# A change to a kernel

A Trainium2 kernel in raw Bass. Each change is traced through the code before it is run; then its result is given, and at the end why.

## The inputs

From the reference program:

~~~python
kernel_name = 'mk_perceiver_d2_seqx_r4_52f1ef'
~~~

The reference program's inputs, by name, type and shape:

~~~text
x: float32 [8, 64, 256]
ctx_1024: float32 [8, 1024, 256]
mask_BxSxS2_bk0: bool [8, 64, 1024]
L0_xattn_Wq: float32 [256, 256]
L0_xattn_Wkv: float32 [512, 256]
L0_xattn_Wo: float32 [256, 256]
L0_xattn_nbias: float32 [1]
L0_attn_W_B: float32 [256, 256]
L0_attn_b_B: float32 [256]
L0_attn_W_C: float32 [256, 256]
L0_attn_b_C: float32 [256]
L0_attn_W_dt1: float32 [256, 64]
L0_attn_b_dt1: float32 [64]
L0_attn_W_dt2: float32 [64, 256]
L0_attn_b_dt2: float32 [256]
L0_attn_omega_base: float32 [256]
L0_attn_D: float32 [256]
L0_attn_W_out: float32 [256, 256]
L0_attn_b_out: float32 [256]
L0_ffn_q_w: float32 [256, 256]
L0_ffn_q_b: float32 [256]
L0_ffn_k_w: float32 [256, 128]
L0_ffn_k_b: float32 [128]
L0_ffn_v_w: float32 [256, 128]
L0_ffn_v_b: float32 [128]
L0_ffn_o_w: float32 [256, 256]
L0_ffn_o_b: float32 [256]
L0_ffn_router_w: float32 [256, 8]
L0_ffn_router_b: float32 [8]
L0_ffn_w1: float32 [8, 256, 512]
L0_ffn_b1: float32 [8, 512]
L0_ffn_w2: float32 [8, 512, 256]
L0_ffn_b2: float32 [8, 256]
L1_xattn_w_q: float32 [256, 1024]
L1_xattn_w_k: float32 [256, 1024]
L1_xattn_w_v: float32 [256, 1024]
L1_xattn_w_o: float32 [1024, 256]
L1_attn_Wq: float32 [256, 512]
L1_attn_bq: float32 [512]
L1_attn_Wk: float32 [256, 512]
L1_attn_bk: float32 [512]
L1_attn_Wv: float32 [256, 512]
L1_attn_bv: float32 [512]
L1_attn_Wo: float32 [512, 256]
L1_attn_bo: float32 [256]
L1_attn_alpha: float32 [8, 64]
L1_attn_aug_param: float32 [1, 8, 64]
L1_attn_ln_scale: float32 [256]
L1_attn_ln_bias: float32 [256]
L1_ffn_Wg: float32 [256, 8]
L1_ffn_bg: float32 [8]
L1_ffn_W1: float32 [8, 256, 1024]
L1_ffn_b1: float32 [8, 1024]
L1_ffn_W2: float32 [8, 1024, 256]
L1_ffn_b2: float32 [8, 256]
~~~

## The kernel

This version passes the check below. Parts that the changes do not touch are left out, as marked.

~~~python
import concourse.bass as bass
from concourse import mybir
from contextlib import ExitStack
F32 = mybir.dt.float32
F32R = mybir.dt.float32r
BF16 = mybir.dt.bfloat16
U8 = mybir.dt.uint8
ALU = mybir.AluOpType
ACT = mybir.ActivationFunctionType
AX = mybir.AxisListType.X
P = 128
B, T, D = 8, 64, 256
NT = B * T
TT = NT // P
DC = D // P
S = 1024
# ... lines 17 to 20 left out
def bc(ap, axis, n):
    v = ap.unsqueeze(axis)
    shape = list(v.shape)
    shape[axis] = n
    return v.broadcast_to(shape)
# ... lines 26 to 35 left out
    def step(ins, wait=True):
        count[0] += 1
        ins.then_inc(sem, 1)
        if wait:
            engine.wait_ge(sem, count[0])
    return step
class Core:
    def __init__(self, nc, ctx):
# ... lines 44 to 48 left out
        self.stats = self.sb("stats", [P, TT, 6])
        self.meanvar = self.sb("meanvar", [P, TT, 2])
        self.vareps = self.sb("vareps", [P, TT])
        self.std = self.sb("std", [P, TT])
        self.rstd = self.sb("rstd", [P, TT])
# ... lines 54 to 56 left out
    def sb(self, name, shape, dt=F32, ctx=None):
        return (ctx or self.ctx).enter_context(self.nc.sbuf_tensor(name, shape, dt))
    def sem(self, name):
        s = self.nc.alloc_semaphore(name=name)
        self.sems.append(s)
        return s
# ... lines 63 to 71 left out
    def bank(self, i):
        return self.ps[i // 2][:, 512 * (i % 2):512 * (i % 2) + 512]
class Norm:
    def __init__(self, core, tag):
        self.c = core
        self.var = core.sem(tag + "_ln_var")
        self.std = core.sem(tag + "_ln_std")
        self.xn = core.sem(tag + "_xn_ready")
        self.xnT_psum = core.sem(tag + "_xnT_psum")
        self.xnT = core.sem(tag + "_xnT_ready")
    def vector_stats(self, step, src):
        c, nc = self.c, self.c.nc
        for j in range(TT):
            step(nc.vector.bn_stats(c.stats[:, j, :], src[:, j, :]), j == TT - 1)
        for j in range(TT):
            step(nc.vector.bn_aggr(c.meanvar[:, j, :], c.stats[:, j, :]), j == TT - 1)
    def vector_norm(self, eng, step, src, dst, eps, ready):
# ... lines 89 to 102 stand in the diff
        self.vector_transposed(eng)
    def vector_transposed(self, eng):
        c, nc = self.c, self.c.nc
        eng.wait_ge(self.xnT_psum, TT)
        nc.vector.tensor_copy(c.xnT[:, 1, :], c.bank(1)).then_inc(self.xnT, 1)
    def scalar_std(self, eng):
        c, nc = self.c, self.c.nc
        eng.wait_ge(self.var, 1)
        nc.scalar.activation(c.std[:], c.vareps[:], ACT.Sqrt).then_inc(self.std, 1)
    def scalar(self, eng):
        c, nc = self.c, self.c.nc
        self.scalar_std(eng)
        self.scalar_transposed(eng)
    def scalar_transposed(self, eng):
        c, nc = self.c, self.c.nc
        eng.wait_ge(self.xnT_psum, TT)
        nc.scalar.copy(c.xnT[:, 0, :], c.bank(0)).then_inc(self.xnT, 1)
    def tensor(self, eng, warm=12):
        c, nc = self.c, self.c.nc
        c.warm(7, warm)
        for j in range(TT):
            eng.wait_ge(self.xn, j + 1)
            for k in range(DC):
                last = nc.tensor.transpose(c.bank(k)[:, j * P:(j + 1) * P], c.xn[:, j, k * P:(k + 1) * P],
                                           c.ident[:])
            last.then_inc(self.xnT_psum, 1)
        eng.wait_ge(self.xnT, DC)
def product3(nc, out, a, b, start, stop, skip=False):
    for n, (i, j) in enumerate(((0, 0), (0, 1), (1, 0))):
        last = nc.tensor.matmul(out, a[i], b[j], start=start and n == 0, stop=stop and n == 2,
                                skip_group_check=skip)
    return last
def xattn0(core, x_d, ctxT_d, maskT_d, wqT_d, wkvT_d, woT_d, nbias_d):
    nc = core.nc
    H, HD = 16, 16
    HC = P // HD
# ... lines 139 to 143 left out
    with ExitStack() as ctx:
        sb = lambda name, shape, dt=F32: core.sb("a_" + name, shape, dt, ctx)
        sem = lambda name: core.sem("a_" + name)
# ... lines 147 to 149 left out
        wo = sb("wo", [P, 4, D])
# ... lines 151 to 155 left out
        v = [sb(f"v{i}", [P, KT, H, 2 * HD]) for i in range(2)]
# ... lines 157 to 165 left out
        u = sb("u", [P, NU, H * T])
        pr = sb("pr", [P, NP, H * T])
        num, den = sb("num", [P, 4, T]), sb("den", [P, 4, T])
        oT = sb("oT", [P, 4, B, T])
        x_in, wkv_in, w_in, const = sem("x_in"), sem("wkv_in"), sem("w_in"), sem("const")
# ... lines 171 to 177 left out
        s_psum, u_ready, p_ready, pv = sem("s_psum"), sem("u_ready"), sem("p_ready"), sem("pv")
        num_ready, den_psum, wo_in = sem("num_ready"), sem("den_psum"), sem("wo_in")
        v_ones, wo_zero, ident_ready = sem("v_ones"), sem("wo_zero"), sem("ident_ready")
        o_ready, y_psum, x_out = sem("o_ready"), sem("y_psum"), sem("x_out")
        norm = Norm(core, "a")
# ... lines 183 to 185 left out
        def _(sp):
# ... lines 187 to 198 left out
            for j in range(4):
                sp.dma_start(wo[32 * j:32 * j + HD, :, :], woT_d[HD * j:HD * j + HD, :].rearrange(
# ... lines 201 to 209 left out
        def _(pool):
# ... lines 211 to 216 left out
            step(g.affine_select(out=headmask[:], in_=headmask[:], compare_op=ALU.is_ge, fill=0.0,
                                 base=0, pattern=[[-HD, HC]], channel_multiplier=1))
            step(g.affine_select(out=headmask[:], in_=headmask[:], compare_op=ALU.is_ge, fill=0.0,
                                 base=HD - 1, pattern=[[HD, HC]], channel_multiplier=-1))
            step(g.tensor_tensor(halfmask[:], headmask[:, 0:HC // 2], headmask[:, HC // 2:HC], ALU.add))
            g.tensor_tensor(pairmask[:], halfmask[:, 0:2], halfmask[:, 2:4], ALU.add).then_inc(const, 1)
            step(g.memset(spread[:], 0.0))
            g.affine_select(out=spread[:], in_=spread[:], compare_op=ALU.not_equal, fill=1.0, base=-HD,
                            pattern=[[-32, 4], [0, 32]], channel_multiplier=1).then_inc(const, 1)
            g.memset(wo[:], 0.0).then_inc(wo_zero, 1)
            for i in range(2):
                g.memset(v[i][:, :, :, HD:2 * HD], 1.0).then_inc(v_ones, 1)
        @block.scalar
        def _(act):
            A = nc.scalar
            def split(b, c):
# ... lines 233 to 235 left out
                A.copy(ctx_hi[b % 2][:, c, :], ctxT[:, c, :]).then_inc(hi_ready, 1)
            def queries(b):
                if b >= 2:
                    act.wait_ge(s_psum, KT * (b - 1))
                for g in range(HR):
                    A.activation(qd[b % 2][:, :, g, :], qT[:, :, b * T:(b + 1) * T], ACT.Copy,
                                 scale=pairmask[:, g:g + 1]).then_inc(qd_ready, 1)
            def evict(b, n):
                act.wait_ge(kv_psum, PIECES * b + n + 1)
                bank = core.bank(4 + n % 2)
                if n < 4:
                    c, h = n % 2, n // 2
                    if b >= 2:
                        act.wait_ge(s_psum, KT * (b - 1))
                    A.copy(kT[b % 2][:, c, 512 * h:512 * h + 512], bank).then_inc(kv_ready, 1)
                else:
                    if b >= 2:
                        act.wait_ge(pv, KT * (b - 1))
                    A.copy(v[b % 2][:, 2 * (n - 4):2 * (n - 4) + 2, :, 0:HD],
                           bank.rearrange("p (k h d) -> p k h d", k=2, h=H)).then_inc(kv_ready, 1)
            def numerators(b):
                act.wait_ge(pv, KT * (b + 1))
                if b >= 1:
                    act.wait_ge(o_ready, b)
                A.copy(num[:], core.bank(6 + b % 2)[:, 0:256].rearrange("p (h t) -> p h t", t=T)
                       ).then_inc(num_ready, 1)
            def squares(n):
# ... lines 263 to 265 left out
                A.activation(pr[:, n % NP, :], u[:, n % NU, :], ACT.Square, bias=nb[:],
                             scale=HD ** -0.5).then_inc(p_ready, 1)
            act.wait_ge(wkv_in, 16)
            A.copy(wkv_hi[:], wkv[:]).then_inc(w_hi, 1)
# ... lines 270 to 282 left out
            for c in range(DC):
                act.wait_ge(q_psum, c + 1)
                A.copy(qT[:, c, :], core.bank(2 + c)).then_inc(q_ready, 1)
            act.wait_ge(const, 1)
# ... lines 287 to 308 left out
        def _(dve):
            V = nc.vector
            step = stepper(dve, dve_step)
            def remainder(b, c):
                dve.wait_ge(hi_ready, DC * b + c + 1)
                V.tensor_tensor(ctx_lo[b % 2][:, c, :], ctxT[:, c, :], ctx_hi[b % 2][:, c, :].bitcast(F32),
                                ALU.subtract).then_inc(lo_ready, 1)
            def limits(b):
                dve.wait_ge(mask_in, 16 * b + 16)
                V.tensor_scalar(big[:], mask_u8[:], -BIG, BIG, ALU.mult, ALU.add).then_inc(mask_read, 1)
                dve.wait_ge(mask_read, b + 1)
                V.tensor_scalar(cap[b % 2][:], bc(big[:], 2, DC * HR), floor[:], None, ALU.add).then_inc(cap_ready, 1)
            def clamp(n):
                b, k = n // KT, n % KT
                dve.wait_ge(s_psum, 2 * (n // 2) + 2)
# ... lines 324 to 328 left out
                V.scalar_tensor_tensor(u[:, n % NU, :].rearrange("p (r w) -> p r w", r=RT),
                                       core.psum[:, 0:2048].rearrange("p (r w) -> p r w", r=RT)[:, :, side], floor[:],
                                       bc(cap[b % 2][:, k, :, :].rearrange("p h t -> p (h t)"), 1, RT), ALU.max,
                                       ALU.min).then_inc(u_ready, 1)
            def normalize(b):
# ... lines 334 to 337 left out
                V.tensor_tensor(oT[:, :, b, :], num[:], den[:], ALU.mult).then_inc(o_ready, 1)
            dve.wait_ge(w_hi, 1)
            V.tensor_tensor(wkv_lo[:], wkv[:], wkv_hi[:].bitcast(F32), ALU.subtract).then_inc(w_lo, 1)
# ... lines 341 to 365 left out
            for j in range(2):
                dve.wait_ge(y_psum, j + 1)
                V.tensor_tensor(x[:, 2 * j:2 * j + 2, :], x[:, 2 * j:2 * j + 2, :],
                                core.bank(4 + j).rearrange("p (j d) -> p j d", d=D), ALU.add).then_inc(x_out, 1)
        @block.tensor
        def _(pe):
# ... lines 372 to 433 left out
            def project(j):
                pe.wait_ge(o_ready, 2 * j + 2)
                for i in range(4):
                    last = t.matmul(core.bank(4 + j // 2)[:, D * (j % 2):D * (j % 2) + D],
                                    oT[:, i, 2 * j:2 * j + 2, :].rearrange("p b q -> p (b q)"), wo[:, i, :],
                                    start=i == 0, stop=i == 3)
                if j % 2:
                    last.then_inc(y_psum, 1)
# ... lines 442 to 488 left out
def memory0(core, a):
# ... lines 490 to 495 left out
    with ExitStack() as ctx:
        sb = lambda name, shape, dt=F32: core.sb("b_" + name, shape, dt, ctx)
        sem = lambda name: core.sem("b_" + name)
# ... lines 499 to 514 left out
        dt_in, e_in, b_in, c_in, o_in = sem("dt_in"), sem("e_in"), sem("b_in"), sem("c_in"), sem("o_in")
        rows_in = sem("rows_in")
        const, rows_ready, pool_step, dve_step = sem("const"), sem("rows_ready"), sem("pool_step"), sem("dve_step")
# ... lines 518 to 525 left out
        y_psum, base_ready, x_out = sem("y_psum"), sem("base_ready"), sem("x_out")
        norm = Norm(core, "b")
        x, xn, xnT = core.x, core.xn, core.xnT
        part = lambda v, h: v[:, 2 * h:2 * h + 2, :]
        sums = lambda i, h: core.bank(i + h).rearrange("p (j d) -> p j d", d=D)
# ... lines 531 to 564 left out
        def _(act):
# ... lines 566 to 575 left out
            for h in range(HALVES):
# ... lines 577 to 579 left out
                for i in range(len(factors)):
                    A.activation(part(square[i], h), part(ez, h), ACT.Square, bias=shift[:, i:i + 1],
                                 scale=gain).then_inc(square_ready, 1)
# ... lines 583 to 655 left out
        def _(pe):
# ... lines 657 to 662 left out
            def project(first, lhsT, w, j):
                for c in range(DC):
                    last = t.matmul(tile(first, j), lhsT[:, c, j * P:(j + 1) * P], w[:, c, :], start=False,
                                    stop=c == DC - 1, skip_group_check=True)
                return last
# ... lines 668 to 726 left out
        self.c, self.top, self.scale, self.tag = core, top, scale, tag
        sb = lambda name, shape: core.sb(tag + name, shape, F32, ctx)
# ... lines 729 to 735 left out
        sem = lambda name: core.sem(tag + "_gate_" + name)
        self.inn, self.const = sem("in"), sem("const")
        self.logits, self.shifted, self.exp = sem("logits"), sem("shifted"), sem("exp")
# ... lines 739 to 748 left out
        V = self.c.nc.vector
# ... lines 750 to 769 left out
        last = V.scalar_tensor_tensor(w[:], self.rank[:], float(self.top), p[:], ALU.is_lt, ALU.mult)
# ... lines 771 to 780 left out
        A = self.c.nc.scalar
# ... lines 782 to 791 left out
class Experts:
# ... lines 793 to 797 left out
        sb = lambda name, shape, dt=F32: core.sb(tag + name, shape, dt, ctx)
# ... lines 799 to 808 left out
        sem = lambda name: core.sem(tag + "_" + name)
# ... lines 810 to 820 left out
    def load(self, sp, e, i, w1_d, w2_d):
        rows = self.HF * P
        one = slice(e, e + 1) if isinstance(e, int) else bass.ds(e, 1)
        if i < 2:
            src = w1_d[one, :, i * rows:(i + 1) * rows].rearrange("o (c p) f -> (o p) c f", p=P)
            dst = self.w1[i]
        else:
            src = w2_d[one, (i - 2) * rows:(i - 1) * rows, :].rearrange("o (f p) d -> (o p) f d", p=P)
            dst = self.w2[i - 2]
# ... lines 830 to 871 left out
        A, NF = self.c.nc.scalar, self.NF
# ... lines 873 to 895 left out
        V, x = self.c.nc.vector, self.c.x
# ... lines 897 to 1011 left out
def ffn0(core, a):
    nc = core.nc
    H, HD = 16, 8
    HP = H // 2
    with ExitStack() as ctx:
        sem = lambda name: core.sem("c_" + name)
# ... lines 1018 to 1021 left out
        norm = Norm(core, "c")
        x, xn, xnT = core.x, core.xn, core.xnT
        with ExitStack() as inner:
            sb = lambda name, shape, dt=F32: core.sb("c_" + name, shape, dt, inner)
            wq, wk, wv = (sb(n, [P, DC, P]) for n in ("wq", "wk", "wv"))
            wo, bo = sb("wo", [P, D]), sb("bo", [P, DC])
# ... lines 1028 to 1036 left out
            w_in, const, pool_step, dve_step = sem("w_in"), sem("const"), sem("pool_step"), sem("dve_step")
            qk_psum, v_psum, qk_ready, kd_dve, kd_pool, vd_ready = (sem("qk_psum"), sem("v_psum"), sem("qk_ready"),
                                                                    sem("kd_dve"), sem("kd_pool"), sem("vd_ready"))
            s_psum, s_shifted, p_ready, pT_psum, pT_ready = (sem("s_psum"), sem("s_shifted"), sem("p_ready"),
                                                             sem("pT_psum"), sem("pT_ready"))
            o_psum, o_ready, oT_psum, oT_ready, m_psum = (sem("o_psum"), sem("o_ready"), sem("oT_psum"),
# ... lines 1043 to 1075 left out
            def _(act):
# ... lines 1077 to 1087 left out
                for j in range(TT):
# ... lines 1089 to 1091 left out
                    nc.scalar.activation(pr[:, j % 2, :, :], pr[:, j % 2, :, :], ACT.Exp,
                                         scale=HD ** -0.5).then_inc(p_ready, 1)
# ... lines 1094 to 1194 left out
def xattn1(core, a):
    nc = core.nc
    H, HD = 16, 64
    HP = H // 2
    NG = HP // 2
    x, xn, xnT = core.x, core.xn, core.xnT
    with ExitStack() as ctx:
# ... lines 1202 to 1211 left out
        s_psum, max_ready, exp_ready = core.sem("e_s_psum"), core.sem("e_max_ready"), core.sem("e_exp_ready")
        recip, p_ready = core.sem("e_recip"), core.sem("e_p_ready")
        norm = Norm(core, "e")
# ... lines 1215 to 1265 left out
        with ExitStack() as inner:
            sb = lambda name, shape, dt=F32: core.sb("e_" + name, shape, dt, inner)
            sem = lambda name: core.sem("e_" + name)
            wq, wk = sb("wq", [P, DC, H * HD]), sb("wk", [P, HP, D])
# ... lines 1270 to 1295 left out
            def _(act):
# ... lines 1297 to 1304 left out
                for p in range(HP):
                    high(p)
                    if p < 2:
                        act.wait_ge(wk_in, 16)
                        ps = slice(HALF * p, HALF * (p + 1))
                        nc.scalar.copy(wk2[0][:, ps, :], wk[:, ps, :]).then_inc(wk_hi, 1)
                    elif p < 4:
                        act.wait_ge(t_in, 16)
                        nc.scalar.copy(cT[0][:, p - 2, :], rawT[:, p - 2, :]).then_inc(t_hi, 1)
# ... lines 1314 to 1322 left out
            def _(dve):
                norm.vector(dve, stepper(dve, dve_step))
                for p in range(HP):
                    dve.wait_ge(q_hi, p + 1)
                    nc.vector.tensor_tensor(q2[1][:, p, :], core.bank(2 + p % 2), q2[0][:, p, :].bitcast(F32),
                                            ALU.subtract).then_inc(q_lo, 1)
                for half in range(2):
                    for u in range(H * half + 1, H * (half + 1), 2):
                        dve.wait_ge(c_psum, u + 1)
                        nc.vector.tensor_scalar(into(u), core.bank(4 + u % NB).rearrange("p (b q) -> p b q", b=B),
                                                HD ** -0.5, None, ALU.mult).then_inc(c_dve, 1)
# ... lines 1334 to 1364 left out
        wv, wo = core.sb("g_wv", [P, DC, H * HD], F32, ctx), core.sb("g_wo", [P, HP, D], F32, ctx)
        v_in = core.sem("g_w_in")
        with ExitStack() as inner:
# ... lines 1368 to 1376 left out
            def _(sp):
# ... lines 1378 to 1384 left out
                sp.dma_start(wv[:], a["L1_xattn_w_v"].rearrange("(c p) o -> p c o", p=P)).then_inc(v_in, 16)
                sp.dma_start(wo[:], a["L1_xattn_w_o"].rearrange("(h p) o -> p h o", p=P)).then_inc(v_in, 16)
            @block.gpsimd
            def _(pool):
                def keys(b):
                    for i in range(4):
                        ks = slice(KT // 4 * i, KT // 4 * (i + 1))
                        pool.wait_ge(n_hi, 2 * b + i // 2 + 1)
                        nc.gpsimd.tensor_tensor(cN[1][:, ks, :], raw[:, ks, :], cN[0][:, ks, :].bitcast(F32),
                                                ALU.subtract).then_inc(n_lo, 1)
# ... lines 1395 to 1399 left out
            def _(act):
                def context_features(b):
                    act.wait_ge(t_in, 16 * b + 16)
                    wait_if_positive(act, s_psum, HP * b)
                    for c in range(DC):
                        nc.scalar.copy(cT[0][:, c, :], rawT[:, c, :]).then_inc(t_hi, 1)
                def context_keys(b):
                    act.wait_ge(n_in, 16 * b + 16)
                    wait_if_positive(act, o_psum, HP * b)
                    for i in range(2):
                        ks = slice(KT // 2 * i, KT // 2 * (i + 1))
                        nc.scalar.copy(cN[0][:, ks, :], raw[:, ks, :]).then_inc(n_hi, 1)
# ... lines 1412 to 1414 left out
                def high(b, p):
# ... lines 1416 to 1419 left out
                    nc.scalar.copy(pT[0][:, g, :, P * (p % 2):P * (p % 2) + P],
                                   core.ps[2][:].rearrange("p (k n) -> p k n", n=P)).then_inc(pT_hi, 1)
                def outputs(b, g):
                    act.wait_ge(o_psum, HP * b + 2 * g + 2)
                    dst = qc[:, :, b, 2 * P * g:2 * P * g + 2 * P] if isinstance(b, int) else \
                        qc[:, :, bass.ds(b, 1), 2 * P * g:2 * P * g + 2 * P].rearrange("p c o n -> p c (o n)")
                    nc.scalar.copy(dst, core.bank(6 + g % 2).rearrange("p (c n) -> p c n", c=DC)
                                   ).then_inc(o_read, 1)
                def batch(b):
# ... lines 1429 to 1434 left out
                    for p in range(3, HP):
# ... lines 1436 to 1438 left out
                        if p == 4:
                            outputs(b, 0)
                            if more:
                                act.wait_ge(s_psum, HP * b + HALF)
# ... lines 1443 to 1461 left out
            def _(dve):
                def low(b, p):
# ... lines 1464 to 1466 left out
                    nc.vector.tensor_tensor(pT[1][:, g, :, cols], core.ps[2][:].rearrange("p (k n) -> p k n", n=P),
                                            pT[0][:, g, :, cols].bitcast(F32), ALU.subtract).then_inc(pT_lo, 1)
# ... lines 1469 to 1534 left out
        with ExitStack() as inner:
# ... lines 1536 to 1538 left out
            v_psum, oT_act, oT_dve, y_psum, x_out = (sem("v_psum"), sem("oT_act"), sem("oT_dve"), sem("y_psum"),
                                                     sem("x_out"))
            block = inner.enter_context(nc.Block())
            @block.scalar
            def _(act):
                for p in range(0, HP, 2):
                    act.wait_ge(v_psum, p + 1)
                    nc.scalar.copy(oT[:, p, :], core.bank(p % 4)).then_inc(oT_act, 1)
            @block.vector
            def _(dve):
                for p in range(1, HP, 2):
                    dve.wait_ge(v_psum, p + 1)
                    nc.vector.tensor_copy(oT[:, p, :], core.bank(p % 4)).then_inc(oT_dve, 1)
                for j in range(2):
                    dve.wait_ge(y_psum, j + 1)
                    nc.vector.tensor_tensor(x[:, 2 * j:2 * j + 2, :], x[:, 2 * j:2 * j + 2, :],
                                            core.bank(4 + j).rearrange("p (j d) -> p j d", d=D),
                                            ALU.add).then_inc(x_out, 1)
            @block.tensor
            def _(pe):
                pe.wait_ge(v_in, 32)
                for p in range(HP):
                    if p >= 4:
                        pe.wait_ge(oT_dve if p % 2 else oT_act, (p - 4) // 2 + 1)
                    for g in range(2):
                        h = 2 * p + g
                        for c in range(DC):
                            last = nc.tensor.matmul(core.bank(p % 4)[HD * g:HD * g + HD, :],
                                                    wv[:, c, h * HD:(h + 1) * HD],
                                                    qc[:, c, :, h * T:(h + 1) * T], start=c == 0,
                                                    stop=c == DC - 1)
                    last.then_inc(v_psum, 1)
                pe.wait_ge(oT_act, HP // 2)
                pe.wait_ge(oT_dve, HP // 2)
                for j in range(TT):
                    for p in range(HP):
                        last = nc.tensor.matmul(core.bank(4 + j // 2)[:, D * (j % 2):D * (j % 2) + D],
                                                oT[:, p, j * P:(j + 1) * P], wo[:, p, :], start=p == 0,
                                                stop=p == HP - 1)
                    if j % 2:
                        last.then_inc(y_psum, 1)
def attn1(core, a, mixture):
    nc = core.nc
    H, HD = 8, 64
    HC = H * HD // P
    EPS = 1e-6
    Y_BANKS = (0, 1, 6, 7)
    x, xn, xnT = core.x, core.xn, core.xnT
    with ExitStack() as ctx:
        sb = lambda name, shape, dt=F32: core.sb("h_" + name, shape, dt, ctx)
        sem = lambda name: core.sem("h_" + name)
        wq, wk, wv = (sb(n, [P, DC, H * HD]) for n in ("wq", "wk", "wv"))
        wo = sb("wo", [P, HC, D])
        bq, bk, bv, alpha, aug = (sb(n, [P, HC]) for n in ("bq", "bk", "bv", "alpha", "aug"))
        decay, rest = sb("decay", [P, HC]), sb("rest", [P, HC])
# ... lines 1594 to 1606 stand in the diff
        state, x_biased = sem("state"), sem("x_biased")
        decay_ready, q_ready, prod_ready, v_ready, sig_ready = (sem("decay_ready"), sem("q_ready"),
                                                                sem("prod_ready"), sem("v_ready"),
                                                                sem("sig_ready"))
# ... lines 1611 to 1618 stand in the diff
            def load(dst, src, sem):
                sp.dma_start(dst[:], a["L1_attn_" + src].rearrange("(c p) o -> p c o", p=P)).then_inc(sem, 16)
            load(wq, "Wq", q_in)
            for dst, src in ((bq, "bq"), (bk, "bk"), (bv, "bv"), (alpha, "alpha"), (aug, "aug_param")):
                sp.dma_start(dst[:], a["L1_attn_" + src]).then_inc(w_in, 16)
            load(wk, "Wk", k_in)
            load(wv, "Wv", v_in)
            load(wo, "Wo", o_in)
            for dst, src in ((bo, "bo"), (lns, "ln_scale"), (lnb, "ln_bias")):
                sp.dma_start(dst[:], a["L1_attn_" + src].partition_broadcast(P)).then_inc(end_in, 16)
            mixture.prepare_sync(sp)
        WEIGHTS = 16 * 5
        @block.gpsimd
# ... lines 1632 to 1637 stand in the diff
            step(g.affine_select(out=sel[:], in_=sel[:], compare_op=ALU.is_ge, fill=0.0, base=0,
                                 pattern=[[2 * HD, HC], [-HD, H]], channel_multiplier=1))
            g.affine_select(out=sel[:], in_=sel[:], compare_op=ALU.is_ge, fill=0.0, base=HD - 1,
                            pattern=[[-2 * HD, HC], [HD, H]], channel_multiplier=-1).then_inc(const, 1)
            step(g.memset(selT[:], 1.0))
            step(g.affine_select(out=selT[:], in_=selT[:], compare_op=ALU.is_ge, fill=0.0, base=0,
                                 pattern=[[2 * HD, HC], [1, P]], channel_multiplier=-HD))
# ... lines 1645 to 1651 stand in the diff
            pool.wait_ge(end_in, 48)
# ... lines 1653 to 1659 stand in the diff
        @block.scalar
        def _(act):
            A = nc.scalar
            norm.scalar(act)
            act.wait_ge(w_in, WEIGHTS)
            A.activation(decay[:], alpha[:], ACT.Sigmoid).then_inc(decay_ready, 1)
            for c in range(HC):
                act.wait_ge(q_psum, c + 1)
                A.activation(q[:, c, :], core.bank(2 + c % 2), ACT.Identity, bias=bq[:, c:c + 1]).then_inc(q_ready, 1)
# ... lines 1669 to 1682 stand in the diff
            V = nc.vector
            step = stepper(dve, dve_step)
            norm.vector(dve, step)
            dve.wait_ge(w_in, WEIGHTS)
            dve.wait_ge(decay_ready, 1)
            step(V.tensor_scalar(rest[:], decay[:], -1.0, 1.0, ALU.mult, ALU.add))
            for c in range(HC):
                dve.wait_ge(k_psum, c + 1)
                dve.wait_ge(q_ready, c + 1)
                V.scalar_tensor_tensor(prod[:, c, :], core.bank(4 + c % 2), bk[:, c:c + 1], q[:, c, :],
                                       ALU.add, ALU.mult).then_inc(prod_ready, 1)
            dve.wait_ge(s_psum, 1)
            lg = core.bank(0)[:, 0:TT * H].rearrange("p (j h) -> p j h", h=H)
            step(V.reduce_max(mx[:], lg, AX))
            V.tensor_tensor(at[:], lg, bc(mx[:], 2, H), ALU.subtract).then_inc(shifted, 1)
            dve.wait_ge(exp_ready, 1)
            step(V.reduce_sum(sm[:], at[:], AX))
# ... lines 1700 to 1726 stand in the diff
                        pe.wait_ge(read, c - 1)
                    for i in range(DC):
                        last = t.matmul(core.bank(first_bank + c % 2), w[:, i, c * P:(c + 1) * P], xnT[:, i, :],
                                        start=i == 0, stop=i == DC - 1)
                    last.then_inc(done, 1)
# ... lines 1732 to 1762 stand in the diff
    RING = 8
    EARLY = 6
    BS = 64
    def __init__(self, core, ctx, tag, weights, norm, out_d):
        self.c, self.tag, self.norm, self.out_d = core, tag, norm, out_d
        self.rw_d, self.rb_d, self.w1_d, self.b1_d, self.w2_d, self.b2_d = weights
        self.F = 8 * P
        self.NF = self.F // P
        self.EXTRA = (NT - 1) // self.BS
        self.NB = E + self.EXTRA
        self.NP = (self.NB + 1) // 2
        self.NG = (self.NP + 1) // 2
        sb = lambda name, shape, dt=F32: core.sb(tag + name, shape, dt, ctx)
        self.w1 = [sb(f"_w1_{i}", [P, DC, self.F]) for i in range(self.EARLY)]
        self.w2 = [sb(f"_w2_{i}", [P, self.NF, D]) for i in range(self.EARLY)]
# ... lines 1778 to 1785 left out
        sem = lambda name: core.sem(tag + "_" + name)
        self.gate_in, self.b_in, self.const = sem("gate_in"), sem("b_in"), sem("const")
# ... lines 1788 to 1819 left out
    def prepare_gpsimd(self, pool):
        g = self.c.nc.gpsimd
        step = stepper(pool, self.pool_step)
        exact = dict(allow_small_or_imprecise_dtypes=True)
        g.iota(self.slots[:], [[1, 2 * P * self.NG]], base=0, channel_multiplier=0, **exact).then_inc(self.const, 1)
        g.iota(self.rows[:], [[P, self.NP]], base=0, channel_multiplier=1, **exact).then_inc(self.const, 1)
        g.iota(self.order[:], [[1, E]], base=-E, channel_multiplier=0, **exact).then_inc(self.const, 1)
        g.iota(self.first[:], [[-self.BS, E]], base=(E - 1) * self.BS, channel_multiplier=0, **exact).then_inc(self.const, 1)
        g.iota(self.steps[:], [[self.BS, self.EXTRA]], base=self.BS, channel_multiplier=0, **exact).then_inc(self.const, 1)
        g.iota(self.index[:], [[1, self.EXTRA]], base=0, channel_multiplier=0, **exact).then_inc(self.const, 1)
        g.memset(self.one[:], 1.0).then_inc(self.const, 1)
        g.memset(self.ones[:], 1.0).then_inc(self.const, 1)
        step(g.memset(self.tri[:], 1.0))
        g.affine_select(out=self.tri[:], in_=self.tri[:], compare_op=ALU.is_gt, fill=0.0, base=0,
                        pattern=[[1, P]], channel_multiplier=-1).then_inc(self.const, 1)
        step(g.memset(self.eye[:], 0.0))
        g.affine_select(out=self.eye[:], in_=self.eye[:], compare_op=ALU.not_equal, fill=1.0, base=0,
                        pattern=[[-1, P]], channel_multiplier=1).then_inc(self.const, 1)
    def run(self):
        core, nc, norm, tag = self.c, self.c.nc, self.norm, self.tag
        x, xn, xnT = core.x, core.xn, core.xnT
        NP, NG, NF, RING, EXTRA, BS = self.NP, self.NG, self.NF, self.RING, self.EXTRA, self.BS
# ... lines 1842 to 1844 left out
        with ExitStack() as ctx:
# ... lines 1846 to 1873 left out
            logits, shifted, exped, mine_ready = sem("logits"), sem("shifted"), sem("exped"), sem("mine_ready")
            counts, mineT_psum, mineT_ready = sem("counts"), sem("mineT_psum"), sem("mineT_ready")
            expert_ready, diag_ready = sem("expert_ready"), sem("diag_ready")
            row_psum, row_ready = sem("row_psum"), sem("row_ready")
            perm_ready, permT_ready = sem("perm_ready"), sem("permT_ready")
            g_psum, xg_ready, h_psum, h_biased = sem("g_psum"), sem("xg_ready"), sem("h_psum"), sem("h_biased")
            h_ready, hT_psum, hT_ready, y_psum = sem("h_ready"), sem("hT_psum"), sem("hT_ready"), sem("y_psum")
            y_hi, y_lo, placed = sem("y_hi"), sem("y_lo"), sem("placed")
            x_out, stored = sem("x_out"), sem("stored")
# ... lines 1883 to 1888 left out
            def _(sp):
                def reload(p, experts):
# ... lines 1891 to 1896 left out
                    sp.wait_ge(y_psum, 2 * (p - RP + 1))
# ... lines 1898 to 1911 left out
                for i in range(2):
                    sp.wait_ge(x_out, 2 * i + 2)
# ... lines 1914 to 1916 left out
            def _(act):
# ... lines 1918 to 1920 left out
                A.copy(xs[0][:], xn[:]).then_inc(xs_hi, 1)
                act.wait_ge(shifted, 1)
                A.activation(ex[:], lg[:], ACT.Exp).then_inc(exped, 1)
                act.wait_ge(mineT_psum, 1)
                A.copy(mineT[:], y_bank[0:E, :]).then_inc(mineT_ready, 1)
                act.wait_ge(row_psum, 1)
                A.copy(slotrow[:], route_bank).then_inc(row_ready, 1)
                def turned(n):
                    act.wait_ge(hT_psum, n + 1)
                    if n >= 2:
                        act.wait_ge(y_psum, n - 1)
                    rows = rows_of(n // 2)
                    A.copy(hT[n % 2][:, :, 0:rows],
                           hT_bank(n)[:, 0:4 * rows].rearrange("p (f n) -> p f n", f=4)).then_inc(hT_ready, 1)
                def high(p):
                    act.wait_ge(y_psum, 2 * p + 2)
# ... lines 1937 to 1939 left out
                    A.copy(y[p % 2][0][0:rows, :], y_bank[0:rows, 0:D]).then_inc(y_hi, 1)
# ... lines 1941 to 1950 left out
            def _(dve):
# ... lines 1952 to 1955 left out
                V.tensor_tensor(xs[1][:], xn[:], xs[0][:].bitcast(F32), ALU.subtract).then_inc(xs_lo, 1)
                dve.wait_ge(self.const, self.CONSTANTS)
# ... lines 1958 to 1960 left out
                step(V.tensor_tensor(lg[:], by_expert(slice(0, TT * E)), bc(self.rb[:], 1, TT), ALU.add))
                step(V.reduce_max(mx[:], lg[:], AX))
                V.tensor_tensor(lg[:], lg[:], bc(mx[:], 2, E), ALU.subtract).then_inc(shifted, 1)
                dve.wait_ge(shifted, 1)
                step(V.scalar_tensor_tensor(cand[:], lg[:], 0.0, bc(self.order[:], 1, TT), ALU.is_ge, ALU.mult))
                step(V.tensor_reduce(best[:], cand[:], AX, ALU.min))
                V.tensor_tensor(mine[:], bc(self.order[:], 1, TT), bc(best[:], 2, E),
# ... lines 1968 to 1970 left out
                step(V.tensor_tensor(more[:], bc(total, 2, EXTRA), bc(self.steps[:], 1, E), ALU.is_gt))
                step(V.reduce_sum(extra[:], more[:], AX))
                step(V.tensor_tensor_scan(last_x[:], self.ones[:, 0:E], extra[:], 0.0, ALU.mult, ALU.add))
                step(V.tensor_tensor(first_x[:], last_x[:], extra[:], ALU.subtract))
                step(V.scalar_tensor_tensor(jump[:], first_x[:], float(BS), self.first[:], ALU.mult, ALU.add))
                step(V.scalar_tensor_tensor(over[:], rank, float(BS), bc(jump[:], 1, TT), ALU.is_ge, ALU.mult))
                step(V.tensor_tensor(over[:], over[:], rank, ALU.add))
# ... lines 1978 to 1980 left out
                step(V.tensor_scalar(best[:], best[:], float(BS), float(E * BS), ALU.mult, ALU.add))
                step(V.tensor_tensor(slot[:], best[:], place[:], ALU.add))
# ... lines 1983 to 2025 left out
                def low(p):
                    dve.wait_ge(y_hi, p + 1)
                    rows = rows_of(p)
                    V.tensor_tensor(y[p % 2][1][0:rows, :], y_bank[0:rows, 0:D],
                                    y[p % 2][0][0:rows, :].bitcast(F32), ALU.subtract).then_inc(y_lo, 1)
# ... lines 2031 to 2042 left out
                for j in range(TT):
                    V.scalar_tensor_tensor(x[:, j, :], acc(j), top[:, j:j + 1], x[:, j, :], ALU.mult,
                                           ALU.add).then_inc(x_out, 1)
            @block.tensor
            def _(pe):
# ... lines 2048 to 2080 left out
                def hidden(n):
# ... lines 2082 to 2088 left out
                    for c in range(DC):
                        for k in self.blocks(p):
                            first, at = P * (p % 2) + BS * (k % 2), BS * (k % 2)
# ... lines 2092 to 2106 left out
                def output(n):
# ... lines 2108 to 2114 left out
                    for f in range(4):
                        for k in self.blocks(p):
                            at = BS * (k % 2)
# ... lines 2118 to 2138 left out
                for j in range(TT):
                    t.matmul(acc(j), mineT[:, j * P:(j + 1) * P], self.b2[:], start=j % 2 == 0, stop=False,
                             skip_group_check=True)
# ... lines 2142 to 2154 left out
        norm = Norm(core, "j")
# ... lines 2156 to 2160 left out
        core = Core(nc, ctx)
# ... lines 2162 to 2197 left out
~~~

## The check

Each version is built for the chip and then run in the instruction-level simulator with its race detector on. The run must end, and the outputs must be finite and agree with the reference within bounds. A version can fail by a data race, a semaphore race, a deadlock, NaN or inf, wrong values, a read of memory that it has not written, or a refusal by the build. The simulator fills memory that was never written with NaN and refuses most reads of bytes that still belong to an earlier tile. The race detector takes semaphore waits and drains, with what follows from them, as order. Queue order serves between TensorE's matmuls and transposes, except in the row-tile case below; on another engine it does not order a compute instruction's write after an earlier compute instruction's read, whatever the distance. It also counts as data races, when nothing orders them, two engines on one PSUM bank and 32-partition quadrant, reads included; two matmuls from different row tiles of one tiling mode into one bank and quadrant; and two Pool instructions in which different Q7 cores both read or both write the same 16 partitions, the cores being counted from each operand's start partition. A wait on an engine's compute instruction covers its earlier compute instructions. Most reads of SBUF or PSUM bytes last written under another tensor's name are refused, padding included.

## Change 1, to the kernel above

~~~diff
--- before.py
+++ after.py
@@ -89,14 +89,17 @@
         c, nc = self.c, self.c.nc
         self.vector_stats(step, src)
         nc.vector.tensor_scalar(c.vareps[:], c.meanvar[:, :, 1], eps, None, ALU.add).then_inc(self.var, 1)
+        self.vector_rstd(eng, step)
+        for j in range(TT):
+            nc.vector.tensor_scalar(dst[:, j, :], src[:, j, :], c.meanvar[:, j, 0:1], c.rstd[:, j:j + 1],
+                                    ALU.subtract, ALU.mult).then_inc(ready, 1)
+    def vector_rstd(self, eng, step):
+        c, nc = self.c, self.c.nc
         eng.wait_ge(self.std, 1)
         step(nc.vector.reciprocal(c.rstd[:], c.std[:]))
         step(nc.vector.tensor_tensor(c.newton[:], c.rstd[:], c.rstd[:], ALU.mult))
         step(nc.vector.scalar_tensor_tensor(c.newton[:], c.newton[:], -0.5, c.vareps[:], ALU.mult, ALU.mult))
         step(nc.vector.scalar_tensor_tensor(c.rstd[:], c.newton[:], 1.5, c.rstd[:], ALU.add, ALU.mult))
-        for j in range(TT):
-            nc.vector.tensor_scalar(dst[:, j, :], src[:, j, :], c.meanvar[:, j, 0:1], c.rstd[:, j:j + 1],
-                                    ALU.subtract, ALU.mult).then_inc(ready, 1)
     def vector(self, eng, step):
         c, nc = self.c, self.c.nc
         self.vector_norm(eng, step, c.x, c.xn, LN_EPS, self.xn)
@@ -1594,13 +1597,13 @@
         bo, lns, lnb = (sb(n, [P, D]) for n in ("bo", "lns", "lnb"))
         carry = sb("carry", [P, NT])
         dcarry = sb("dcarry", [P, HC, NT])
-        sel = sb("sel", [P, HC, H])
+        sel, share = sb("sel", [P, HC, H]), sb("share", [P, P])
         selT = sb("selT", [H, HC, P])
         wide = lambda name: sb(name, [P, HC, NT])
         q, prod, v, u, st, sig = wide("q"), wide("prod"), wide("v"), wide("u"), wide("st"), wide("sig")
         at, mx, sm = sb("at", [P, TT, H]), sb("mx", [P, TT]), sb("sm", [P, TT])
         atT = sb("atT", [H, NT])
-        y = sb("y", [P, TT, D])
+        y = st[:].rearrange("p c n -> p (c n)")[:, 0:TT * D].rearrange("p (j d) -> p j d", d=D)
         w_in, const, pool_step, dve_step = sem("w_in"), sem("const"), sem("pool_step"), sem("dve_step")
         q_in, k_in, v_in, o_in, end_in = sem("q_in"), sem("k_in"), sem("v_in"), sem("o_in"), sem("end_in")
         q_psum, k_psum, v_psum = sem("q_psum"), sem("k_psum"), sem("v_psum")
@@ -1611,8 +1614,10 @@
         s_psum, shifted, exp_ready, at_ready = sem("s_psum"), sem("shifted"), sem("exp_ready"), sem("at_ready")
         atT_psum, atT_ready, row_psum, o_ready = (sem("atT_psum"), sem("atT_ready"), sem("row_psum"),
                                                   sem("o_ready"))
-        y_psum, out_ready, x_out, rest_ready = sem("y_psum"), sem("out_ready"), sem("x_out"), sem("rest_ready")
+        y_psum, x_out, rest_ready = sem("y_psum"), sem("x_out"), sem("rest_ready")
+        last_ready = sem("last_ready")
         norm, norm2 = Norm(core, "h"), Norm(core, "i")
+        Y = lambda j: core.bank(Y_BANKS[j])[:, 0:D]
         block = ctx.enter_context(nc.Block())
         @block.sync
         def _(sp):
@@ -1632,6 +1637,7 @@
         def _(pool):
             g = nc.gpsimd
             step = stepper(pool, pool_step)
+            g.memset(share[:], 1.0 / P).then_inc(const, 1)
             step(g.memset(carry[:], 1.0))
             g.memset(carry[:].rearrange("p (b t) -> p b t", t=T)[:, :, 0:1], 0.0).then_inc(const, 1)
             step(g.memset(sel[:], 1.0))
@@ -1645,7 +1651,7 @@
             g.affine_select(out=selT[:], in_=selT[:], compare_op=ALU.is_ge, fill=0.0, base=HD - 1,
                             pattern=[[-2 * HD, HC], [-1, P]], channel_multiplier=HD).then_inc(const, 1)
             pool.wait_ge(decay_ready, 1)
-            pool.wait_ge(const, 1)
+            pool.wait_ge(const, 2)
             for c in range(HC):
                 g.tensor_scalar(dcarry[:, c, :], carry[:], decay[:, c:c + 1], None,
                                 ALU.mult).then_inc(rest_ready, 1)
@@ -1653,7 +1659,7 @@
             pool.wait_ge(norm.xn, TT)
             g.tensor_tensor(x[:], x[:], bc(lnb[:], 1, TT), ALU.add).then_inc(x_biased, 1)
             pool.wait_ge(sig_ready, HC)
-            for c in range(HC):
+            for c in range(HC - 1):
                 pool.wait_ge(state, c + 1)
                 g.tensor_tensor(prod[:, c, :], u[:, c, :], sig[:, c, :], ALU.add).then_inc(o_ready, 1)
             mixture.prepare_gpsimd(pool)
@@ -1669,14 +1675,14 @@
             for c in range(HC):
                 act.wait_ge(q_ready, c + 1)
                 A.activation(sig[:, c, :], q[:, c, :], ACT.Sigmoid, scale=aug[:, c:c + 1]).then_inc(sig_ready, 1)
+            act.wait_ge(shifted, 1)
+            A.activation(at[:], at[:], ACT.Exp, scale=HD ** -0.5).then_inc(exp_ready, 1)
             for c in range(HC):
-                if c == HC // 2:
-                    act.wait_ge(shifted, 1)
-                    A.activation(at[:], at[:], ACT.Exp, scale=HD ** -0.5).then_inc(exp_ready, 1)
                 act.wait_ge(v_psum, c + 1)
                 A.activation(v[:, c, :], core.bank(6 + c % 2), ACT.Identity, bias=bv[:, c:c + 1]).then_inc(v_ready, 1)
-            act.wait_ge(atT_psum, 1)
-            A.copy(atT[:], core.bank(1)[0:H, :]).then_inc(atT_ready, 1)
+                if c == 0:
+                    act.wait_ge(atT_psum, 1)
+                    A.copy(atT[:], core.bank(1)[0:H, :]).then_inc(atT_ready, 1)
             norm2.scalar_std(act)
         @block.vector
         def _(dve):
@@ -1700,27 +1706,35 @@
             step(V.reciprocal(sm[:], sm[:]))
             V.tensor_tensor(at[:], at[:], bc(sm[:], 2, H), ALU.mult).then_inc(at_ready, 1)
             dve.wait_ge(rest_ready, HC)
-            dve.wait_ge(v_ready, HC)
             dve.wait_ge(sig_ready, HC)
             for c in range(HC):
                 dve.wait_ge(row_psum, c + 1)
+                dve.wait_ge(v_ready, c + 1)
                 step(V.scalar_tensor_tensor(u[:, c, :], core.bank(2 + c), rest[:, c:c + 1], v[:, c, :],
                                             ALU.mult, ALU.mult))
                 step(V.tensor_tensor_scan(st[:, c, :], dcarry[:, c, :], u[:, c, :], 0.0, ALU.mult, ALU.add))
                 V.tensor_tensor(u[:, c, :], st[:, c, :], q[:, c, :], ALU.mult).then_inc(state, 1)
+            dve.wait_ge(state, HC)
+            V.tensor_tensor(prod[:, HC - 1, :], u[:, HC - 1, :], sig[:, HC - 1, :], ALU.add).then_inc(last_ready, 1)
             dve.wait_ge(end_in, 48)
             for j in range(TT):
                 dve.wait_ge(y_psum, j + 1)
-                step(V.tensor_tensor(y[:, j, :], core.bank(Y_BANKS[j])[:, 0:D], bo[:], ALU.add), j == TT - 1)
-            norm2.vector_norm(dve, step, y, y, EPS, out_ready)
-            dve.wait_ge(out_ready, TT)
-            step(V.tensor_tensor(y[:], y[:], bc(lns[:], 1, TT), ALU.mult))
+                step(V.bn_stats(core.stats[:, j, :], Y(j)), False)
+            for j in range(TT):
+                step(V.bn_aggr(core.meanvar[:, j, :], core.stats[:, j, :]), j == TT - 1)
+            V.tensor_scalar(core.vareps[:], core.meanvar[:, :, 1], EPS, None, ALU.add).then_inc(norm2.var, 1)
+            for j in range(TT):
+                step(V.scalar_tensor_tensor(y[:, j, :], Y(j), core.meanvar[:, j, 0:1], lns[:], ALU.subtract, ALU.mult),
+                     False)
+            norm2.vector_rstd(dve, step)
             dve.wait_ge(x_biased, 1)
-            V.tensor_tensor(x[:], x[:], y[:], ALU.add).then_inc(x_out, 1)
+            for j in range(TT):
+                V.scalar_tensor_tensor(x[:, j, :], y[:, j, :], core.rstd[:, j:j + 1], x[:, j, :], ALU.mult, ALU.add
+                                       ).then_inc(x_out, 1)
         @block.tensor
         def _(pe):
             t = nc.tensor
-            norm.tensor(pe)
+            norm.tensor(pe, 16)
             def project(w, first_bank, done, read, start, end):
                 for c in range(start, end):
                     if c >= 2:
@@ -1732,31 +1746,47 @@
             pe.wait_ge(q_in, 16)
             project(wq, 2, q_psum, q_ready, 0, HC)
             pe.wait_ge(k_in, 16)
-            project(wk, 4, k_psum, prod_ready, 0, HC)
+            pe.wait_ge(const, 4)
+            def sums(c):
+                pe.wait_ge(prod_ready, c + 1)
+                for j in range(TT):
+                    last = t.matmul(core.bank(0)[:, j * H:(j + 1) * H], prod[:, c, j * P:(j + 1) * P], sel[:, c, :],
+                                    start=c == j == 0, stop=c == HC - 1, skip_group_check=True)
+                return last
+            def row(c):
+                pe.wait_ge(atT_ready, 1)
+                t.matmul(core.bank(2 + c), selT[:, c, :], atT[:], start=True, stop=True).then_inc(row_psum, 1)
+            for c in range(HC):
+                project(wk, 4, k_psum, prod_ready, c, c + 1)
+                if c >= 1:
+                    sums(c - 1)
+            sums(HC - 1).then_inc(s_psum, 1)
             pe.wait_ge(v_in, 16)
-            project(wv, 6, v_psum, v_ready, 0, HC // 2)
-            pe.wait_ge(o_in, 16)
-            pe.wait_ge(const, 3)
-            pe.wait_ge(prod_ready, HC)
-            for j in range(TT):
-                for c in range(HC):
-                    last = t.matmul(core.bank(0)[:, j * H:(j + 1) * H], prod[:, c, j * P:(j + 1) * P], sel[:, c, :],
-                                    start=c == 0, stop=c == HC - 1)
-            last.then_inc(s_psum, 1)
-            project(wv, 6, v_psum, v_ready, HC // 2, HC)
+            project(wv, 6, v_psum, v_ready, 0, 1)
             pe.wait_ge(at_ready, 1)
             for j in range(TT):
                 last = t.transpose(core.bank(1)[0:H, j * P:(j + 1) * P], at[:, j, :], core.ident[:])
             last.then_inc(atT_psum, 1)
-            pe.wait_ge(atT_ready, 1)
+            project(wv, 6, v_psum, v_ready, 1, 2)
+            row(0)
+            row(1)
+            project(wv, 6, v_psum, v_ready, 2, 3)
+            row(2)
+            project(wv, 6, v_psum, v_ready, 3, 4)
+            row(3)
+            pe.wait_ge(o_in, 16)
+            pe.wait_ge(end_in, 48)
+            pe.wait_ge(v_ready, HC)
+            for j in range(TT):
+                t.matmul(Y(j), share[:], bo[:], start=True, stop=False, skip_group_check=True)
             for c in range(HC):
-                t.matmul(core.bank(2 + c), selT[:, c, :], atT[:], start=True, stop=True).then_inc(row_psum, 1)
-            pe.wait_ge(v_ready, HC)
-            for c in range(HC):
-                pe.wait_ge(o_ready, c + 1)
+                if c < HC - 1:
+                    pe.wait_ge(o_ready, c + 1)
+                else:
+                    pe.wait_ge(last_ready, 1)
                 for j in range(TT):
-                    last = t.matmul(core.bank(Y_BANKS[j])[:, 0:D], prod[:, c, j * P:(j + 1) * P], wo[:, c, :],
-                                    start=c == 0, stop=c == HC - 1, skip_group_check=True)
+                    last = t.matmul(Y(j), prod[:, c, j * P:(j + 1) * P], wo[:, c, :], start=False, stop=c == HC - 1,
+                                    skip_group_check=True)
                     if c == HC - 1:
                         last.then_inc(y_psum, 1)
 class Routed:
~~~

### Trace

1. The hunks, in order.
- Norm: the rstd chain moves into `vector_rstd`, in the same order.
- attn1 buffers: new `share` [P, P]; `y` becomes a view of `st`.
- Semaphores: `out_ready` goes, `last_ready` comes; `Y(j)` names banks 0, 1, 6, 7.
- Pool: the `share` memset increments `const`; the wait becomes `const` 2; the `prod` loop is one trip shorter.
- ACT: Exp moves ahead of the v loop; the `atT` copy follows v piece 0.
- DVE: `v_ready` is waited per c; DVE makes the last `prod`; statistics read PSUM; the tail is fused.
- PE: warm 16; `sums` interleaved with K; rows interleaved with V; a bias matmul by `share`.

2. Norm. `vector_norm` still issues stats, vareps, rstd, then the four outputs, so its other users see no change. `norm2.vector_rstd(dve, step)` waits on `norm2.std`, which `norm2.scalar_std(act)` raises after `norm2.var`, raised once by the new vareps line. This closes.

3. `const`. Pool increments: share 1, carry 2, sel 3, selT 4. Can `pool.wait_ge(const, 2)` be met without carry? The stepped `memset(carry)` waits on Pool after the share memset, so share is done before carry's second memset is issued. sel's increment comes after later step waits that cover carry. PE's `const` 4 covers share, sel and selT, all issued before Pool waits for `decay_ready`. No ambiguity.

4. `y` over `st`. `st` is [128, 4, 512], so 2048 elements per partition; the view takes 1024 as [4, 256], that is c = 0 and 1. The last reader of `st` is the `u` product at c = 3. `dve.wait_ge(state, HC)` covers all four before any `y` write. The bytes keep the name `st`. Closed.

5. PE, `sums`. HC = 4, H = 8. At c = 0, j = 0, `start=c == j == 0` clears bank 0 on four quadrants. j = 1..3 write columns 8..31 with clear bits and overwrite; c = 1..3 add. The columns are disjoint, as the Trainium skill's PSUM page requires when only the first matmul in a bank carries the clear. Bank 0 held transposes; `norm.tensor` waited `xnT` DC, so ACT has read them. K pieces use banks 4 and 5. Piece 2 waits `prod_ready` 1, piece 3 waits 2. `sums(3)` waits 4 and raises `s_psum`; DVE reads `lg` only then.

6. Deadlock. PE issues v0, then waits `at_ready`. DVE needs `exp_ready`; ACT gives it after q and sig, before any v wait. PE transposes to bank 1 and issues v1; ACT does v0, then `atT`. `row(0)` waits `atT_ready`, which needs only v0 and the transposes. v2 waits `v_ready` 1, v3 waits 2; ACT proceeds. Pool's `rest_ready` needs only decay and const. `state` drives Pool for c = 0..2, giving `o_ready` 3, and DVE gives `last_ready`. No cycle.

7. Bank reuse. `row(0..3)` write banks 2..5. Banks 2 and 3 were read for q by ACT before `atT_ready`; banks 4 and 5 were read for `prod` before `prod_ready` 4. The bias matmul writes bank 0 (lg reads finished before `at_ready`), bank 1 (ACT read before `atT_ready`), and banks 6 and 7 (`v_ready` 4). DVE may still be reading banks 2 to 5, which are different banks. Bias values: 128 × (1/128) × bo = bo, with bo broadcast and `end_in` 48 waited. `start=True` clears each bank; the twelve prod matmuls for c = 0..2 and the last four then add.

8. `prod[3]` on DVE. Its `u` operand is covered by `state` 4, sig by `sig_ready`, and PE's earlier read of `prod[3]` by `s_psum`. Pool's `prod[0..2]` writes follow `state`, hence `s_psum` also. Closed.

9. Statistics. `step(V.bn_stats(core.stats[:, j, :], Y(j)), False)` never waits on its own completion, where `vector_stats` waits at j = 3. Does `bn_aggr` read stats unordered? Queue: stats0, stats1, stats2, stats3, aggr0, aggr1, aggr2, aggr3. aggr0 reads bytes written four places earlier; aggr3 reads stats3 with aggr0..2 between. Each read-after-write pair has three DVE instructions between. The Trainium skill's VectorE page says that a read straight after the write is stale, and that one intervening DVE op removes this, as a semaphore does. The check's explicit refusal whatever the distance concerns a write after a read. The pair thus rests on distance rather than a wait: the weakest place in the change.

10. Writes after reads on DVE here. `stats`: norm 1's last `bn_aggr` was waited. `meanvar` and `rstd`: norm 1's outputs read them without a step, but `eng.wait_ge(self.xnT_psum, TT)` follows PE's `xn` waits and covers them. `vareps` and `newton`: all earlier reads stepped, and ACT's read covered by `std`. `bn_aggr` is waited at j = 3 before vareps.

11. Tail. The four `y` writes are unwaited, but `vector_rstd` waits four steps that cover them. `Y(j)` is one PSUM input, with a [P, 1] scalar and `lns` in SBUF: legal. Final: y × rstd + x, with x already carrying lnb by `x_biased`. That is ((Y − mean)·lns)·rstd + lnb + x, the same sum as before. bn_stats reads bank 0 while PE finishes bank 1: different banks. `x_out` now counts 4; the printed lines of attn1 hold no wait on it.

12. Weighing. Banks, counts, aliasing and arithmetic close. The riskiest new access is `bn_aggr` reading `core.stats` with no wait; it closes only through the three DVE instructions between each pair. If the detector demands a wait there, the first failure would be a data race. The forecast leans narrowly to a pass.

Verdict before the run: it passes the check (chance of passing: 56 in 100).

### Result

The version failed with a data race.

~~~text
RaceCondition: Single-core race (core 0)
READ(stats) without proper synchronization with prior op WRITE(stats) which is DVE instruction #696, but this READ is only synchronized with DVE instructions through #695.
Prior Instruction I-7408 : DVE BNStats wait:S[h_y_psum]>=1 out=[dt.float32@stats_set:[[24, 128], [1, 6]]] in=[dt.float32@ps_set:[[4096, 128], [1, 256]]]  update:S[h_dve_step]++1
Current Instruction I-7415 : DVE BNStatsAggregate out=[dt.float32@meanvar_set:[[8, 128], [1, 2]]] in=[dt.float32@stats_set:[[24, 128], [1, 6]]]  update:S[h_dve_step]++1
~~~

## Trying a fix

Step 9 names it: prior `BNStats` I-7408 (`h_y_psum>=1`, so j = 0) is DVE #696, while the `BNStatsAggregate` read is synchronized only through #695. Distance gives no order. The `False` must become `j == TT - 1`, whose wait covers all four writes.

~~~diff
--- before.py
+++ after.py
@@ -1720,5 +1720,5 @@
             for j in range(TT):
                 dve.wait_ge(y_psum, j + 1)
-                step(V.bn_stats(core.stats[:, j, :], Y(j)), False)
+                step(V.bn_stats(core.stats[:, j, :], Y(j)), j == TT - 1)
             for j in range(TT):
                 step(V.bn_aggr(core.meanvar[:, j, :], core.stats[:, j, :]), j == TT - 1)
~~~

The fourth `bn_stats` is now followed by a wait on `h_dve_step` at the full count, so every `bn_aggr` reads finished `stats`. No increment is added, so no later count moves, and no other engine needs DVE here, so no deadlock arises. The unwaited `y` writes are covered by the waits in `vector_rstd`. What remains is a fault that this race hid, in the fused tail or the PSUM reuse; both recount cleanly. Chance of passing: 93 in 100.

The patched version passed the check.

The run confirms that one wait after the fourth `bn_stats` orders all four `stats` writes before the `bn_aggr` reads, and that no second fault lay behind the race; the patched version was not run on a chip. One sentence of the try is too broad: ACT does need DVE here, since `norm2.scalar_std(act)` waits for `norm2.var`, which DVE raises later. There is still no deadlock, because the added wait counts only DVE's own increments. The patch cures the fault with a real order. It gives up only the freedom of the first `bn_aggr` to issue before the last `bn_stats` completes. The fused tail stays whole.

## Why change 1 failed

The deciding rule comes from the check: a VectorE read of what an earlier VectorE compute instruction wrote needs a semaphore wait or a drain, at any distance, since queue order serves between TensorE's matmuls and transposes, except in the row-tile case, and not between VectorE's compute instructions. Before the change, `vector_stats`, reached through `norm2.vector_norm`, supplied that wait.

On a chip, the Trainium skill's VectorE page measured that one intervening DVE op removes the stale read, and every pair here has three. By that page only the checker objects. Its measured cases are other ops, and bn_stats was not run; it also notes that AWS's compiler wants a semaphore.

The trace in hindsight. Step 9 went wrong. It found the exact lines and called them the weakest place, then closed them: "The pair thus rests on distance rather than a wait". It took "whatever the distance", written for a write after a read, as leave for a read after a write. It also used a chip measurement to decide what the detector accepts.

The printed `vector_stats` showed the contrast, and step 9 even noted it: the older loop waits at j = 3. The claim in step 12 that the access "closes only through the three DVE instructions" fails with step 9, and so does the verdict. The distances hold on recount: four statistics, and three instructions between each write and its read. The trace named no second fault, and the patched version showed none.

To carry over. When a change inlines a VectorE helper, check that between each write and the VectorE read of it there still stands a wait or a drain that covers the write. It need not end the writing loop: the unwaited `y` writes here are covered by the waits in `vector_rstd`. Under this check, intervening DVE instructions do not replace that order, even where the chip measurement is lenient.
